# Cross-engine ordering in the fused attention and convolution kernel: result-tile store accounting on the sync queue, and waits around the shared `ps_p` scratch and the running-maximum tile

A Trainium2 kernel in raw Bass, reviewed for correctness before it was run.

## The reference

~~~python
import numpy as np
import jax
import jax.numpy as jnp
def _softmax(x, axis=-1):
    return jax.nn.softmax(x, axis=axis)
def _gelu(x):
    return jax.nn.gelu(x, approximate=True)
def _silu(x):
    return jax.nn.silu(x)
def _sigmoid(x):
    return jax.nn.sigmoid(x)
def _layernorm(x, axis=-1, eps=1e-5):
    m = jnp.mean(x, axis=axis, keepdims=True)
    v = jnp.var(x, axis=axis, keepdims=True)
    return (x - m) / jnp.sqrt(v + eps)
def _scatter_add(tgt, idx, src, axis=0):
    return tgt.at[idx].add(src)
def _segment_sum(src, seg, n):
    return jax.ops.segment_sum(src, seg, n)
kernel_name = 'mk_conv_seq_d1_conv_nchw256_136b67'
def setup_inputs(seed: int = 0):
    np.random.seed(seed)
    _w = jnp.asarray
    def _rec_inputs():
        import jax
        import jax.numpy as jnp
        _gk = jax.random.key(seed)
        x = -0.0002928 + 1 * jax.random.normal(jax.random.fold_in(_gk, 1), (4, 256, 64, 64), jnp.float32)
        return x
    x = _rec_inputs()
    def _L0_conv_setup():
        import jax, jax.numpy as jnp
        import numpy as np
        B, C, H, W = (4, 256, 64, 64)
        CK = C // 8
        key = jax.random.key(seed)
        ks = jax.random.split(key, 9)
        s = 0.02
        return {'x': jax.random.normal(ks[0], (B, C, H, W), dtype=jnp.float32), 'Wq': jax.random.normal(ks[1], (CK, C), dtype=jnp.float32) * s, 'bq': jnp.zeros((CK,), dtype=jnp.float32), 'Wk': jax.random.normal(ks[2], (CK, C), dtype=jnp.float32) * s, 'bk': jnp.zeros((CK,), dtype=jnp.float32), 'Wv': jax.random.normal(ks[3], (C, C), dtype=jnp.float32) * s, 'bv': jnp.zeros((C,), dtype=jnp.float32), 'gamma': jnp.asarray(0.01, dtype=jnp.float32), 'Wf': jax.random.normal(ks[4], (C, 2 * C), dtype=jnp.float32) * s, 'bf': jnp.zeros((C,), dtype=jnp.float32)}
    _L0_conv_all = _L0_conv_setup()
    _L0_conv_in = {k: v for k, v in _L0_conv_all.items() if k in ('Wq', 'bq', 'Wk', 'bk', 'Wv', 'bv', 'gamma', 'Wf', 'bf', )}
    del _L0_conv_all
    return {
        "x": x,
        "L0_conv_Wq": _L0_conv_in["Wq"],
        "L0_conv_bq": _L0_conv_in["bq"],
        "L0_conv_Wk": _L0_conv_in["Wk"],
        "L0_conv_bk": _L0_conv_in["bk"],
        "L0_conv_Wv": _L0_conv_in["Wv"],
        "L0_conv_bv": _L0_conv_in["bv"],
        "L0_conv_gamma": _L0_conv_in["gamma"],
        "L0_conv_Wf": _L0_conv_in["Wf"],
        "L0_conv_bf": _L0_conv_in["bf"],
    }
def reference(x, L0_conv_Wq, L0_conv_bq, L0_conv_Wk, L0_conv_bk, L0_conv_Wv, L0_conv_bv, L0_conv_gamma, L0_conv_Wf, L0_conv_bf):
    import jax
    import jax.numpy as jnp
    def _L0_conv_ref(x, Wq, bq, Wk, bk, Wv, bv, gamma, Wf, bf):
        import jax, jax.numpy as jnp
        import numpy as np
        B, C, H, W = (4, 256, 64, 64)
        CK = C // 8
        b, c, h, w = x.shape
        n = h * w
        xf = x.reshape(b, c, n)
        q = jnp.einsum('oc,bcn->bon', Wq, xf) + bq[None, :, None]
        k = jnp.einsum('oc,bcn->bon', Wk, xf) + bk[None, :, None]
        v = jnp.einsum('oc,bcn->bon', Wv, xf) + bv[None, :, None]
        d_k = q.shape[1]
        att = jnp.einsum('bdi,bdj->bij', q, k) / jnp.sqrt(jnp.asarray(d_k, x.dtype))
        att = jax.nn.softmax(att, axis=-1)
        out = jnp.einsum('bcj,bij->bci', v, att).reshape(b, c, h, w)
        out = gamma * out
        cat = jnp.concatenate([out, x], axis=1)
        fused = jnp.einsum('oc,bchw->bohw', Wf, cat) + bf[None, :, None, None]
        return fused
    def _gn(v, G=32, eps=1e-5):
        B_, C_, H_, W_ = v.shape
        g = v.reshape(B_, G, C_ // G, H_, W_)
        m = jnp.mean(g, axis=(2, 3, 4), keepdims=True)
        s = jnp.var(g, axis=(2, 3, 4), keepdims=True)
        return ((g - m) / jnp.sqrt(s + eps)).reshape(v.shape)
    def _ln_c(v, eps=1e-6):
        m = jnp.mean(v, axis=1, keepdims=True)
        s = jnp.var(v, axis=1, keepdims=True)
        return (v - m) / jnp.sqrt(s + eps)
    def _ln_t(v, eps=1e-5):
        m = jnp.mean(v, axis=-1, keepdims=True)
        s = jnp.var(v, axis=-1, keepdims=True)
        return (v - m) / jnp.sqrt(s + eps)
    def _to_tokens(v):
        B_, C_, H_, W_ = v.shape
        return v.reshape(B_, C_, H_ * W_).transpose(0, 2, 1)
    def _from_tokens(t, like):
        B_, C_, H_, W_ = like.shape
        return t.transpose(0, 2, 1).reshape(B_, C_, H_, W_)
    x = _L0_conv_ref(x, L0_conv_Wq, L0_conv_bq, L0_conv_Wk, L0_conv_bk, L0_conv_Wv, L0_conv_bv, L0_conv_gamma, L0_conv_Wf, L0_conv_bf)
    return x
_drawn_inputs = setup_inputs
def setup_inputs(seed=0):
    import zlib
    import numpy as np
    out = dict(_drawn_inputs(seed))
    spreads = {'L0_conv_bq': (0.0, 2.0),
     'L0_conv_bk': (0.0, 2.0),
     'L0_conv_bv': (0.0, 2.0),
     'L0_conv_bf': (0.0, 0.1)}
    factors = {'L0_conv_Wq': 25.934, 'L0_conv_Wk': 25.584, 'L0_conv_Wv': 25.517}
    for name, (base, spread) in spreads.items():
        noise = np.random.default_rng([zlib.crc32(name.encode()), seed]).standard_normal(out[name].shape)
        drawn = base * np.exp(spread * noise) if base else spread * noise
        out[name] = jnp.asarray(drawn.astype(out[name].dtype))
    for name, factor in factors.items():
        out[name] = (out[name] * factor).astype(out[name].dtype)
    return out
~~~

## The kernel before

This version failed with a data race:

~~~text
RaceCondition: Single-core race (core 0)
WRITE(ps_p) without proper synchronization with prior op READ(ps_p) which is Activation instruction #94, but this WRITE is only synchronized with Activation instructions through #93.
Prior Instruction I-6147 : ACT Activation wait:S[conv_stored1]>=112 out=[dt.float32@conv_st_set+512:[[1024, 128], [1, 512]]] in=[dt.float32@ps_p_set+512:[[1024, 128], [1, 512]], dt.float32@bias_set+1:[[2, 128], [1, 1]], 1, 0] func=ActivationFunctionType.Identity  update:S[conv_done]++1
Current Instruction I-6150 : ACT Activation out=[dt.float32@ps_p_set:[[1024, 128], [1, 1024]]] in=[dt.float32@raw_set:[[12288, 128], [1, 1024]], 0, 0.1767766952966369, 0] func=ActivationFunctionType.Exp  update:S[p_done]++1
~~~

~~~python
import concourse.bass as bass
from concourse import mybir
from contextlib import ExitStack
F32 = mybir.dt.float32
F32R = mybir.dt.float32r
ALU = mybir.AluOpType
ACT = mybir.ActivationFunctionType
AX_X = mybir.AxisListType.X
P = 128
W = 512
def attention_conv(nc, x, wkqT, wv, wf1T, wf2T, vectors, out):
    IMAGES, C_IN, N = x.shape
    CK = wkqT.shape[1] // 2
    VECTORS = vectors.shape[1]
    KT = C_IN // P
    CHUNKS = N // W
    JT = N // P
    JC = W // P
    I = 256
    BLOCKS = N // I
    IT = I // P
    JQ = 4
    QUADS = JT // JQ
    STEPS = BLOCKS * QUADS
    SLOTS = 12
    AHEAD = 12
    HALVES = 2 * STEPS
    BANKS = 3
    CV = C_IN + 2
    OUTS = 3
    R3 = 3 * CK
    SCALE = float(CK) ** -0.5
    assert C_IN == KT * P == 2 * P and R3 == 96 and CHUNKS == 8 and BLOCKS == 16 and QUADS == 8 and OUTS == 3
    BETWEEN = {4: 8, 5: 9, 6: 10, 7: 11}
    MADE = {q: k for k, q in enumerate((0, 1, 2, 3, 8, 4, 9, 5, 10, 6, 7, 11))}
    USES = [len(range(r, BLOCKS, OUTS)) for r in range(OUTS)]
    x_v = x.rearrange("b (k p) n -> b p k n", p=P)
    out_v = out.rearrange("b (k p) n -> b p k n", p=P)
    conv_d = nc.dram_tensor("conv_d", (IMAGES, C_IN, N), F32, kind="Internal").ap()
    conv_v = conv_d.rearrange("b (k p) n -> b p k n", p=P)
    with ExitStack() as ctx:
        def sb(name, shape, dt):
            return ctx.enter_context(nc.sbuf_tensor(name, shape, dt))
        def sem(name):
            return ctx.enter_context(nc.semaphore(name))
        keys = sb("keys", [R3, N], F32R)
        queries = sb("queries", [R3, N], F32R)
        val_hi = sb("val_hi", [P, JT, CV], F32R)
        val_lo = sb("val_lo", [P, JT, C_IN], F32R)
        raw = sb("raw", [P, SLOTS, JQ, I], F32)
        hi = sb("hi", [P, 2, JQ * I], F32R)
        lo = sb("lo", [P, 2, JQ * I], F32R)
        xf = sb("xf", [P, 2, KT, W], F32)
        conv_st = sb("conv_st", [P, KT, W], F32)
        result = sb("result", [P, OUTS, KT, I], F32)
        o_norm = sb("o_norm", [P, IT, C_IN], F32)
        top = sb("top", [P, 2, JQ, I], F32)
        top_m = sb("top_m", [P, OUTS, I], F32)
        top_j = sb("top_j", [P, I], F32)
        top_col = sb("top_col", [P, IT], F32)
        top_wide = sb("top_wide", [P, IT, P], F32)
        inv = sb("inv", [P, IT], F32)
        ident = sb("ident", [P, P], F32)
        wvf_hi = sb("wvf_hi", [P, KT, C_IN], F32R)
        wvf_lo = sb("wvf_lo", [P, KT, C_IN], F32R)
        wf2_hi = sb("wf2_hi", [P, KT, C_IN], F32R)
        wf2_lo = sb("wf2_lo", [P, KT, C_IN], F32R)
        wkq_hi = sb("wkq_hi", [P, KT, 4, CK], F32R)
        wkq_lo = sb("wkq_lo", [P, KT, 4, CK], F32R)
        kq = sb("kq", [P, W], F32R)
        place_k = sb("place_k", [P, R3], F32R)
        place_q = sb("place_q", [P, R3], F32R)
        vec = sb("vec", [P, VECTORS], F32)
        bias = sb("bias", [P, KT], F32)
        bv_c, bf_c, gam = vec[:, 0:KT], vec[:, KT:2 * KT], vec[:, 2 * KT:2 * KT + 1]
        bkq = vec[:, 2 * KT + 1:2 * KT + 2]
        wv_raw = raw[:, 8, 0:2]
        wf1_raw = raw[:, 8, 2:4]
        wf2_raw = raw[:, 9, 0:2]
        wkq_raw = raw[:, 9, 2, 0:KT * 2 * CK].rearrange("p (k n) -> p k n", k=KT)
        ps_s = ctx.enter_context(nc.psum_tensor("ps_s", [P, BANKS, 2, I], F32))
        ps_p = ctx.enter_context(nc.psum_tensor("ps_p", [P, 2, W], F32))
        ps_t = ctx.enter_context(nc.psum_tensor("ps_t", [P, W], F32))
        ps_o = ctx.enter_context(nc.psum_tensor("ps_o", [P, 2, W], F32))
        wkq_loaded, wvf_loaded, wf2_loaded = sem("wkq_loaded"), sem("wvf_loaded"), sem("wf2_loaded")
        vec_loaded = sem("vec_loaded")
        wkq_hi_done, wf2_hi_done, wvf_hi_done = sem("wkq_hi_done"), sem("wf2_hi_done"), sem("wvf_hi_done")
        wkq_split, wf2_split, wvf_split = sem("wkq_split"), sem("wf2_split"), sem("wvf_split")
        wvf_ready, id_zeroed, id_made, ones_done = sem("wvf_ready"), sem("id_zeroed"), sem("id_made"), sem("ones_done")
        x_loaded = [sem(f"x_loaded{i}") for i in range(2)]
        x_hi_done, x_split = sem("x_hi_done"), sem("x_split")
        kq_ready, kq_hi_done, kq_split = sem("kq_ready"), sem("kq_hi_done"), sem("kq_split")
        k_placed, q_placed, k_out, q_out = sem("k_placed"), sem("q_placed"), sem("k_out"), sem("q_out")
        conv_ready, conv_done = sem("conv_ready"), sem("conv_done")
        conv_stored = [sem(f"conv_stored{i}") for i in range(2)]
        v_ready, v_hi_done, v_free = sem("v_ready"), sem("v_hi_done"), sem("v_free")
        s_ready, raw_done, max_done = sem("s_ready"), sem("raw_done"), sem("max_done")
        top_j_done, top_t_ready, top_col_done = sem("top_j_done"), sem("top_t_ready"), sem("top_col_done")
        top_wide_done, m_ready = sem("top_wide_done"), sem("m_ready")
        m_done, sub0_done = sem("m_done"), sem("sub0_done")
        sub_done, hi_done, p_done, lo_done, pv_done = (
            sem("sub_done"), sem("hi_done"), sem("p_done"), sem("lo_done"), sem("pv_done"))
        o_half_ready = sem("o_half_ready")
        inv_done, o_scaled, o_turned, finished = sem("inv_done"), sem("o_scaled"), sem("o_turned"), sem("finished")
        conv_loaded = [sem(f"conv_loaded{i}") for i in range(OUTS)]
        stored = [sem(f"stored{i}") for i in range(OUTS)]
        def span(c):
            return slice(c * W, (c + 1) * W)
        def snap(eng, value):
            return value if isinstance(value, int) else eng.snap(value)
        def images(eng, project, attend, finish_last):
            def project_image(b, first):
                for c in range(CHUNKS):
                    project(b, c, first)
            def attend_image(b, last_image):
                attend(b, 0, 0, last_image)
                with eng.Fori(0, 4) as t:
                    for k in range(1, 4):
                        attend(b, t * 3 + k, k % 3, last_image)
                for n in range(13, BLOCKS):
                    attend(b, n, n % 3, last_image)
            project_image(0, True)
            with eng.Fori(0, IMAGES - 1) as b:
                attend_image(b, False)
                project_image(b + 1, False)
            attend_image(IMAGES - 1, True)
            finish_last(IMAGES)
        block = ctx.enter_context(nc.Block())
        @block.sync
        def _(sp):
            def load_x(b, c):
                sp.dma_start(xf[:, c % 2], x_v[bass.ds(b, 1), :, :, span(c)].rearrange(
                    "b p k n -> p (b k) n")).then_inc(x_loaded[c % 2], 16)
            def store_conv(b, c):
                for ot in range(KT):
                    sp.wait_ge(conv_done, b * (2 * CHUNKS) + (2 * c + ot + 1))
                    sp.dma_start(conv_v[bass.ds(b, 1), :, ot, span(c)].rearrange("b p n -> p (b n)"),
                                 conv_st[:, ot]).then_inc(conv_stored[ot], 16)
            def load_conv(b, n):
                sp.dma_start(result[:, n % OUTS], conv_v[bass.ds(b, 1), :, :, n * I:(n + 1) * I].rearrange(
                    "b p k n -> p (b k) n")).then_inc(conv_loaded[n % OUTS], 16)
            def store(b, n):
                sp.wait_ge(finished, b * BLOCKS + (n + 1))
                sp.dma_start(out_v[bass.ds(b, 1), :, :, n * I:(n + 1) * I].rearrange("b p k n -> p (b k) n"),
                             result[:, n % OUTS]).then_inc(stored[n % OUTS], 16)
            def project_image(b):
                for c in range(CHUNKS):
                    if c + 2 < CHUNKS:
                        sp.wait_ge(x_split, b * CHUNKS + (c + 1))
                        load_x(b, c + 2)
                    store_conv(b, c)
            def attend_image(b, last_image):
                if not last_image:
                    for c in range(2):
                        sp.wait_ge(x_split, b * CHUNKS + (CHUNKS - 1 + c))
                        load_x(b + 1, c)
                for i in range(2):
                    sp.wait_ge(conv_stored[i], b * (16 * CHUNKS) + 16 * CHUNKS)
                for n in range(OUTS):
                    load_conv(b, n)
                all_stored = [snap(sp, b * (16 * uses) + 16 * uses) for uses in USES]
                for n in range(BLOCKS):
                    store(b, n)
                    if n + OUTS < BLOCKS:
                        sp.wait_ge(stored[n % OUTS], b * (16 * USES[n % OUTS]) + 16 * (n // OUTS + 1))
                        load_conv(b, n + OUTS)
                for i in range(OUTS):
                    sp.wait_ge(stored[i], all_stored[i])
            load_x(0, 0)
            sp.dma_start(vec[:], vectors).then_inc(vec_loaded, 16)
            sp.dma_start(wf2_raw, wf2T.rearrange("(k p) n -> p k n", p=P)).then_inc(wf2_loaded, 16)
            sp.dma_start(wv_raw, wv.rearrange("(k p) n -> p k n", p=P)).then_inc(wvf_loaded, 16)
            sp.dma_start(wf1_raw, wf1T.rearrange("(k p) n -> p k n", p=P)).then_inc(wvf_loaded, 16)
            load_x(0, 1)
            project_image(0)
            with sp.Fori(0, IMAGES - 1) as b:
                attend_image(b, False)
                project_image(b + 1)
            attend_image(IMAGES - 1, True)
        @block.tensor
        def _(pe):
            def fold_weights():
                pe.wait_ge(wvf_loaded, 32)
                pe.wait_ge(vec_loaded, 16)
                for ct in range(KT):
                    for k in range(KT):
                        nc.tensor.matmul(ps_o[:, ct, 0:C_IN], wv_raw[:, k, ct * P:(ct + 1) * P], wf1_raw[:, k, :],
                                         start=(k == 0), stop=(k == KT - 1))
                for ot in range(KT):
                    for k in range(KT):
                        last = nc.tensor.matmul(ps_s[:, 0, ot, 0:1], wf1_raw[:, k, ot * P:(ot + 1) * P], bv_c[:, k:k + 1],
                                                start=(k == 0), stop=(k == KT - 1))
                last.then_inc(wvf_ready, 1)
            def product3(dst, a_hi, a_lo, b_hi, b_lo, halfway=None):
                terms = [(a, b, k) for k in range(KT) for a, b in ((a_hi, b_hi), (a_hi, b_lo), (a_lo, b_hi))]
                for i, (a, b, k) in enumerate(terms):
                    if i == len(terms) // 2 and halfway:
                        halfway()
                    last = nc.tensor.matmul(dst, a(k), b(k), start=(i == 0), stop=(i == len(terms) - 1))
                return last
            def x_hi(c):
                return hi[:, c % 2].rearrange("p (k n) -> p k n", k=KT)
            def x_lo(c):
                return lo[:, c % 2].rearrange("p (k n) -> p k n", k=KT)
            def scores(base, made, bank, jq, n):
                for half in range(2):
                    h = 2 * made + half
                    if not isinstance(h, int) or h >= BANKS:
                        pe.wait_ge(max_done, base + (h - 2))
                    for jl in range(2):
                        j = jq * JQ + 2 * half + jl
                        last = nc.tensor.matmul(ps_s[:, (bank + half) % BANKS, jl], keys[:, j * P:(j + 1) * P],
                                                queries[:, bass.ds(n * I, I)], start=True, stop=True)
                    last.then_inc(s_ready, 1)
            def turn_top(B, done):
                if done is not None:
                    pe.wait_ge(finished, done)
                pe.wait_ge(top_j_done, B + 1)
                for i in range(IT):
                    last = nc.tensor.transpose(ps_t[:, i * P:(i + 1) * P], top_j[:, i * P:(i + 1) * P], ident[:])
                last.then_inc(top_t_ready, 1)
            def spread_top(B):
                pe.wait_ge(top_wide_done, B + 1)
                for i in range(IT):
                    last = nc.tensor.transpose(ps_t[:, I + i * P:I + (i + 1) * P], top_wide[:, i], ident[:])
                last.then_inc(m_ready, 1)
            def turn_out(B):
                pe.wait_ge(o_scaled, B * IT)
                for i in range(IT):
                    for k in range(KT):
                        last = nc.tensor.transpose(ps_t[:, k * I + i * P:k * I + (i + 1) * P],
                                                   o_norm[:, i, k * P:(k + 1) * P], ident[:])
                last.then_inc(o_turned, 1)
            def project(b, c, first):
                C = snap(pe, b * CHUNKS + c)
                start = first and c == 0
                finishing = not first and c == 0
                last_chunk = c == CHUNKS - 1
                def project_kq(c, C):
                    pe.wait_ge(x_split, C + 1)
                    product3(ps_p[:, 0], lambda k: wkq_hi[:, k], lambda k: wkq_lo[:, k],
                             lambda k: x_hi(c)[:, k, :], lambda k: x_lo(c)[:, k, :]).then_inc(kq_ready, 1)
                def place_kq():
                    pe.wait_ge(kq_split, C + 1)
                    nc.tensor.matmul(ps_p[0:R3, 0], place_k[:], kq[:], start=True, stop=True).then_inc(k_placed, 1)
                    if not start:
                        pe.wait_ge(conv_done, C * 2)
                    nc.tensor.matmul(ps_p[0:R3, 1], place_q[:], kq[:], start=True, stop=True).then_inc(q_placed, 1)
                def convolve(dst, ot, halfway=None):
                    product3(dst, lambda k: wf2_hi[:, k, ot * P:(ot + 1) * P],
                             lambda k: wf2_lo[:, k, ot * P:(ot + 1) * P],
                             lambda k: x_hi(c)[:, k, :], lambda k: x_lo(c)[:, k, :], halfway).then_inc(conv_ready, 1)
                def project_values(j):
                    if j % 2 == 0:
                        pe.wait_ge(v_free, C * 2 + (j // 2 + 1))
                    last = product3(ps_o[:, j // 2, (j % 2) * C_IN:(j % 2 + 1) * C_IN],
                                    lambda k: x_hi(c)[:, k, j * P:(j + 1) * P], lambda k: x_lo(c)[:, k, j * P:(j + 1) * P],
                                    lambda k: wvf_hi[:, k], lambda k: wvf_lo[:, k])
                    if j % 2:
                        last.then_inc(v_ready, 1)
                def early_scores(q):
                    scores(b * HALVES, MADE[q], 2 * MADE[q] % BANKS, q % QUADS, q // QUADS)
                if last_chunk:
                    place_kq()
                    project_values(0)
                    pe.wait_ge(k_out, C + 1)
                    early_scores(c)
                    project_values(1)
                    convolve(ps_p[:, 0], 0)
                    project_values(2)
                    project_values(3)
                    turn_top(b * BLOCKS, None)
                    early_scores(BETWEEN[c])
                    pe.wait_ge(q_out, C + 1)
                    convolve(ps_p[:, 1], 1, lambda: spread_top(b * BLOCKS))
                    return
                if start:
                    pe.wait_ge(wkq_split, 1)
                elif finishing:
                    pe.wait_ge(lo_done, b * STEPS)
                else:
                    pe.wait_ge(k_out, C)
                project_kq(c, C)
                if start:
                    fold_weights()
                    pe.wait_ge(wvf_split, 1)
                    pe.wait_ge(ones_done, 1)
                if finishing:
                    turn_out(b * BLOCKS)
                project_values(0)
                project_values(1)
                if start:
                    pe.wait_ge(wf2_split, 1)
                elif finishing:
                    pe.wait_ge(finished, b * BLOCKS)
                else:
                    pe.wait_ge(conv_done, C * 2)
                convolve(ps_t[:], 0, place_kq)
                project_values(2)
                project_values(3)
                pe.wait_ge(k_out, C + 1)
                if c == CHUNKS - 2:
                    project_kq(c + 1, C + 1)
                if c in BETWEEN:
                    early_scores(BETWEEN[c])
                pe.wait_ge(q_out, C + 1)
                convolve(ps_p[:, 1], 1)
                early_scores(c)
            def attend(b, n, r, last_image):
                B = snap(pe, b * BLOCKS + n)
                Q = snap(pe, B * QUADS)
                H = snap(pe, Q * 2)
                first, last_block = isinstance(n, int) and n == 0, isinstance(n, int) and n == BLOCKS - 1
                def scores_ahead(t):
                    if isinstance(n, int) and n * QUADS + t + AHEAD >= STEPS:
                        return
                    a = t + AHEAD
                    for half in range(2):
                        pe.wait_ge(max_done, H + (2 * a + half - 2))
                        for jl in range(2):
                            j = a % QUADS * JQ + 2 * half + jl
                            last = nc.tensor.matmul(ps_s[:, (2 * (QUADS * r + a) + half) % BANKS, jl],
                                                    keys[:, j * P:(j + 1) * P],
                                                    queries[:, bass.ds((n + a // QUADS) * I, I)], start=True, stop=True)
                        last.then_inc(s_ready, 1)
                def values(t, i, v, p, width, opens, closes):
                    for jl in range(JQ):
                        j = t * JQ + jl
                        last = nc.tensor.matmul(ps_o[:, i, 0:width], p[:, t % 2, jl * I + i * P:jl * I + (i + 1) * P],
                                                v[:, j, 0:width], start=opens and jl == 0, stop=closes and jl == JQ - 1,
                                                skip_group_check=True)
                    return last
                def lead(t, i):
                    if t == 0:
                        if first:
                            pe.wait_ge(v_free, b * (2 * CHUNKS) + (2 * CHUNKS + 1 + i))
                        else:
                            pe.wait_ge(o_scaled, B * IT + (i + 1 - IT))
                    values(t, i, val_hi, hi, CV, t == 0, False)
                    values(t, i, val_lo, hi, C_IN, False, False)
                def trail(t, i):
                    last = values(t, i, val_hi, lo, CV, False, t == QUADS - 1)
                    if i == IT - 1:
                        last.then_inc(pv_done, 1)
                    elif t == QUADS - 1:
                        last.then_inc(o_half_ready, 1)
                for t in range(QUADS):
                    pe.wait_ge(hi_done, Q + (t + 1))
                    lead(t, 0)
                    if t == 0:
                        scores_ahead(t)
                        pe.wait_ge(lo_done, Q + (t + 1))
                        trail(t, 0)
                        lead(t, 1)
                        trail(t, 1)
                    elif t == QUADS - 1:
                        pe.wait_ge(lo_done, Q + (t + 1))
                        trail(t, 0)
                        scores_ahead(t)
                        lead(t, 1)
                        trail(t, 1)
                    else:
                        lead(t, 1)
                        if t == 1 and not first:
                            pe.wait_ge(m_done, B + 1)
                            turn_out(B)
                        if t == 5 and not last_block:
                            spread_top(B + 1)
                        scores_ahead(t)
                        pe.wait_ge(lo_done, Q + (t + 1))
                        trail(t, 0)
                        trail(t, 1)
                        if t == 4 and not last_block:
                            turn_top(B + 1, None if first else B)
            def finish_last(b):
                turn_out(b * BLOCKS)
            images(pe, project, attend, finish_last)
        @block.scalar
        def _(act):
            act.dma_start(wkq_raw, wkqT.rearrange("(k p) n -> p k n", p=P)).then_inc(wkq_loaded, 16)
            act.wait_ge(id_made, 1)
            nc.scalar.activation(inv[:, 0:1], ident[:, 0:1], ACT.Exp)
            act.wait_ge(wkq_loaded, 16)
            nc.scalar.activation(wkq_hi[:].rearrange("p k (r u) c -> p k r (u c)", r=2),
                                 wkq_raw.unsqueeze(2).broadcast_to((P, KT, 2, 2 * CK)), ACT.Copy).then_inc(wkq_hi_done, 1)
            def split_x(b, c):
                act.wait_ge(x_loaded[c % 2], b * (8 * CHUNKS) + 16 * (c // 2 + 1))
                nc.scalar.activation(hi[:, c % 2], xf[:, c % 2].rearrange("p k n -> p (k n)"),
                                     ACT.Copy).then_inc(x_hi_done, 1)
            def keep_scores(base, made, bank, slot):
                for half in range(2):
                    act.wait_ge(s_ready, base + (2 * made + half + 1))
                    nc.scalar.activation(raw[:, slot, 2 * half:2 * half + 2], ps_s[:, (bank + half) % BANKS],
                                         ACT.Copy).then_inc(raw_done, 1)
            def keep_top(B, r):
                act.wait_ge(m_ready, B + 1)
                nc.scalar.activation(top_m[:, r], ps_t[:, I:2 * I], ACT.Copy).then_inc(m_done, 1)
            def project(b, c, first):
                C = snap(act, b * CHUNKS + c)
                start = first and c == 0
                finishing = not first and c == 0
                last_chunk = c == CHUNKS - 1
                def kq_hi(C):
                    act.wait_ge(kq_ready, C + 1)
                    nc.scalar.activation(kq[:], ps_p[:, 0], ACT.Identity, bias=bkq).then_inc(kq_hi_done, 1)
                def keys_out():
                    act.wait_ge(k_placed, C + 1)
                    nc.scalar.activation(keys[:, span(c)], ps_p[0:R3, 0], ACT.Copy).then_inc(k_out, 1)
                def queries_out():
                    act.wait_ge(q_placed, C + 1)
                    nc.scalar.activation(queries[:, span(c)], ps_p[0:R3, 1], ACT.Copy).then_inc(q_out, 1)
                def conv_out(src, ot):
                    act.wait_ge(conv_ready, C * 2 + (ot + 1))
                    if not start:
                        act.wait_ge(conv_stored[ot], C * 16)
                    nc.scalar.activation(conv_st[:, ot], src, ACT.Identity, bias=bias[:, ot:ot + 1]).then_inc(conv_done, 1)
                def values_out(h):
                    act.wait_ge(v_ready, C * 2 + (h + 1))
                    nc.scalar.activation(val_hi[:, c * JC + 2 * h:c * JC + 2 * h + 2, 0:C_IN],
                                         ps_o[:, h].rearrange("p (j c) -> p j c", j=2), ACT.Copy).then_inc(v_hi_done, 1)
                def early_scores(q):
                    keep_scores(b * HALVES, MADE[q], 2 * MADE[q] % BANKS, q)
                if last_chunk:
                    keys_out()
                    queries_out()
                    early_scores(c)
                    values_out(0)
                    conv_out(ps_p[:, 0], 0)
                    values_out(1)
                    early_scores(BETWEEN[c])
                    keep_top(b * BLOCKS, 0)
                    conv_out(ps_p[:, 1], 1)
                    act.wait_ge(sub0_done, b + 1)
                    exponentials(b * STEPS, 0, 0)
                    return
                if start:
                    split_x(0, 0)
                    act.wait_ge(wf2_loaded, 16)
                    nc.scalar.activation(wf2_hi[:], wf2_raw, ACT.Copy).then_inc(wf2_hi_done, 1)
                    act.wait_ge(vec_loaded, 16)
                kq_hi(C)
                if start:
                    act.wait_ge(wvf_ready, 1)
                    nc.scalar.activation(wvf_hi[:], ps_o[:, :, 0:C_IN], ACT.Copy, scale=gam).then_inc(wvf_hi_done, 1)
                    act.wait_ge(wvf_split, 1)
                if finishing:
                    act.wait_ge(pv_done, b * STEPS)
                elif not start:
                    act.wait_ge(conv_ready, C * 2)
                split_x(b, c + 1)
                values_out(0)
                keys_out()
                queries_out()
                conv_out(ps_t[:], 0)
                values_out(1)
                if c == CHUNKS - 2:
                    kq_hi(C + 1)
                if c in BETWEEN:
                    early_scores(BETWEEN[c])
                conv_out(ps_p[:, 1], 1)
                early_scores(c)
            def exponentials(Q, t, slot):
                p = t % 2
                nc.scalar.activation(hi[:, p], raw[:, slot].rearrange("p j i -> p (j i)"), ACT.Exp,
                                     scale=SCALE).then_inc(hi_done, 1)
                if not (isinstance(Q, int) and Q + t == 0):
                    act.wait_ge(lo_done, Q + t)
                nc.scalar.activation(ps_p[:].rearrange("p h n -> p (h n)"), raw[:, slot].rearrange("p j i -> p (j i)"),
                                     ACT.Exp, scale=SCALE).then_inc(p_done, 1)
            def attend(b, n, r, last_image):
                B = snap(act, b * BLOCKS + n)
                Q = snap(act, B * QUADS)
                H = snap(act, Q * 2)
                first, last_block = isinstance(n, int) and n == 0, isinstance(n, int) and n == BLOCKS - 1
                for t in range(QUADS):
                    if t < QUADS - 1 or not last_block:
                        if first and t == 0:
                            act.wait_ge(conv_ready, b * (2 * CHUNKS) + 2 * CHUNKS)
                        else:
                            act.wait_ge(pv_done, Q + t)
                        act.wait_ge(sub_done, Q + (t + 2))
                        exponentials(Q, t + 1, (QUADS * r + t + 1) % SLOTS)
                    elif not last_image:
                        act.wait_ge(pv_done, Q + t)
                        split_x(b + 1, 0)
                    if t == 5 and not last_block:
                        keep_top(B + 1, (r + 1) % OUTS)
                    if not (isinstance(n, int) and n * QUADS + t + AHEAD >= STEPS):
                        keep_scores(H, t + AHEAD, 2 * (QUADS * r + t + AHEAD) % BANKS, (QUADS * r + t) % SLOTS)
            images(act, project, attend, lambda b: None)
        @block.vector
        def _(dve):
            nc.vector.memset(val_hi[:, :, C_IN:CV].bitcast(F32), 1.0).then_inc(ones_done, 1)
            dve.wait_ge(wkq_hi_done, 1)
            nc.vector.tensor_tensor(wkq_lo[:].rearrange("p k (r u) c -> p k r (u c)", r=2),
                                    wkq_raw.unsqueeze(2).broadcast_to((P, KT, 2, 2 * CK)),
                                    wkq_hi[:].bitcast(F32).rearrange("p k (r u) c -> p k r (u c)", r=2),
                                    ALU.subtract).then_inc(wkq_split, 1)
            def setup_constants():
                for g, (from_k, from_q) in enumerate([(0, 1), (0, 3), (2, 1)]):
                    s = slice(g * CK, (g + 1) * CK)
                    nc.vector.tensor_copy(place_k[:, s], ident[:, from_k * CK:(from_k + 1) * CK])
                    nc.vector.tensor_copy(place_q[:, s], ident[:, from_q * CK:(from_q + 1) * CK])
            def setup_wf2():
                dve.wait_ge(wf2_hi_done, 1)
                nc.vector.tensor_tensor(wf2_lo[:], wf2_raw, wf2_hi[:].bitcast(F32), ALU.subtract).then_inc(wf2_split, 1)
            def setup_values():
                dve.wait_ge(wvf_hi_done, 1)
                nc.vector.scalar_tensor_tensor(wvf_lo[:], ps_o[:, :, 0:C_IN], gam, wvf_hi[:].bitcast(F32),
                                               ALU.mult, ALU.subtract)
                nc.vector.scalar_tensor_tensor(bias[:], ps_s[:, 0, 0:KT, 0], gam, bf_c, ALU.mult, ALU.add).then_inc(wvf_split, 1)
            dve.sem_inc(v_free, 2)
            def split_x(C, c):
                dve.wait_ge(x_hi_done, C + 1)
                nc.vector.tensor_tensor(lo[:, c % 2], xf[:, c % 2].rearrange("p k n -> p (k n)"), hi[:, c % 2].bitcast(F32),
                                        ALU.subtract).then_inc(x_split, 1)
            def fold_scores(base, made, bank, old, new):
                for half in range(2):
                    h = 2 * made + half
                    j2 = slice(2 * half, 2 * half + 2)
                    scores = ps_s[:, (bank + half) % BANKS]
                    dve.wait_ge(raw_done, base + (h + 1))
                    if old is None:
                        nc.vector.tensor_copy(top[:, new, j2], scores).then_inc(max_done, 1)
                    else:
                        dve.wait_ge(max_done, base + (h - 1))
                        nc.vector.tensor_tensor(top[:, new, j2], scores, top[:, old, j2], ALU.max).then_inc(max_done, 1)
            def reduce_top(folded):
                dve.wait_ge(max_done, folded)
                nc.vector.tensor_reduce(top_j[:].unsqueeze(2), top[:, 0].rearrange("p j i -> p i j"), AX_X,
                                        ALU.max).then_inc(top_j_done, 1)
            def widen_top(B):
                dve.wait_ge(top_t_ready, B + 1)
                turned = ps_t[:, 0:I].rearrange("p (i j) -> p i j", i=IT)
                nc.vector.tensor_reduce(top_col[:].unsqueeze(2), turned, AX_X, ALU.max).then_inc(top_col_done, 1)
                dve.wait_ge(top_col_done, B + 1)
                nc.vector.tensor_tensor(top_wide[:], turned, top_col[:].unsqueeze(2).broadcast_to((P, IT, P)),
                                        ALU.max).then_inc(top_wide_done, 1)
            def subtract_first(B):
                dve.wait_ge(m_done, B + 1)
                nc.vector.tensor_tensor(raw[:, 0], raw[:, 0], top_m[:, 0].unsqueeze(1).broadcast_to((P, JQ, I)),
                                        ALU.subtract).then_inc(sub0_done, 1)
            def split_p(Q, t):
                dve.wait_ge(p_done, Q + (t + 1))
                nc.vector.tensor_tensor(lo[:, t % 2], ps_p[:].rearrange("p h n -> p (h n)"), hi[:, t % 2].bitcast(F32),
                                        ALU.subtract).then_inc(lo_done, 1)
            def normalise(B, i, first=False):
                if i == 0:
                    dve.wait_ge(o_half_ready, B + 1)
                else:
                    dve.wait_ge(pv_done, B * QUADS + QUADS)
                nc.vector.reciprocal(inv[:, i:i + 1], ps_o[:, i, C_IN:C_IN + 1]).then_inc(inv_done, 1)
                dve.wait_ge(inv_done, B * IT + (i + 1))
                if i == 0 and not first:
                    dve.wait_ge(o_turned, B)
                nc.vector.tensor_scalar(o_norm[:, i], ps_o[:, i, 0:C_IN], inv[:, i:i + 1], None,
                                        ALU.mult).then_inc(o_scaled, 1)
            def add_conv(B, r, loaded):
                dve.wait_ge(o_turned, B + 1)
                dve.wait_ge(conv_loaded[r], loaded)
                nc.vector.tensor_tensor(result[:, r], ps_t[:].rearrange("p (k n) -> p k n", k=KT), result[:, r],
                                        ALU.add).then_inc(finished, 1)
            def finish_image(b):
                normalise(b * BLOCKS - 1, 1)
                add_conv(b * BLOCKS - 1, 0, b * (16 * USES[0]))
            def project(b, c, first):
                C = snap(dve, b * CHUNKS + c)
                start = first and c == 0
                finishing = not first and c == 0
                last_chunk = c == CHUNKS - 1
                def kq_lo(C):
                    dve.wait_ge(kq_hi_done, C + 1)
                    tail = kq[2 * CK:4 * CK]
                    nc.vector.scalar_tensor_tensor(tail, ps_p[2 * CK:4 * CK, 0], bkq[2 * CK:4 * CK], tail.bitcast(F32),
                                                   ALU.add, ALU.subtract).then_inc(kq_split, 1)
                def values_lo(h):
                    dve.wait_ge(v_hi_done, C * 2 + (h + 1))
                    j2 = slice(c * JC + 2 * h, c * JC + 2 * h + 2)
                    nc.vector.tensor_tensor(val_lo[:, j2, :], ps_o[:, h].rearrange("p (j c) -> p j c", j=2),
                                            val_hi[:, j2, 0:C_IN].bitcast(F32), ALU.subtract).then_inc(v_free, 1)
                def early_scores(q):
                    fold_scores(b * HALVES, MADE[q], 2 * MADE[q] % BANKS, None if q % QUADS == 0 else q // QUADS, q // QUADS)
                if last_chunk:
                    early_scores(c)
                    values_lo(0)
                    reduce_top(b * HALVES + 2 * MADE[c] + 2)
                    values_lo(1)
                    widen_top(b * BLOCKS)
                    early_scores(BETWEEN[c])
                    subtract_first(b * BLOCKS)
                    split_p(b * STEPS, 0)
                    return
                if start:
                    split_x(0, 0)
                    setup_wf2()
                    dve.wait_ge(id_made, 1)
                    setup_constants()
                if finishing:
                    normalise(b * BLOCKS - 1, 1)
                kq_lo(C)
                if start:
                    setup_values()
                if finishing:
                    add_conv(b * BLOCKS - 1, 0, b * (16 * USES[0]))
                split_x(C + 1, c + 1)
                values_lo(0)
                values_lo(1)
                if c == CHUNKS - 2:
                    kq_lo(C + 1)
                if c in BETWEEN:
                    early_scores(BETWEEN[c])
                early_scores(c)
            def attend(b, n, r, last_image):
                B = snap(dve, b * BLOCKS + n)
                Q = snap(dve, B * QUADS)
                H = snap(dve, Q * 2)
                first, last_block = isinstance(n, int) and n == 0, isinstance(n, int) and n == BLOCKS - 1
                for t in range(QUADS):
                    if t == 0 and not first:
                        normalise(B - 1, 1)
                    if t == 2 and not first:
                        before = (r + OUTS - 1) % OUTS
                        use = (n - 1) // OUTS if isinstance(n, int) else (n - 1 - before) // OUTS
                        add_conv(B - 1, before, b * (16 * USES[before]) + (use * 16 + 16))
                    if t == 4 and not last_block:
                        reduce_top(H + 2 * 2 * QUADS)
                    if t == 5 and not last_block:
                        widen_top(B + 1)
                    if t == QUADS - 1:
                        normalise(B, 0, first)
                    if t < QUADS - 1 or not last_block:
                        split_p(Q, t + 1)
                    elif not last_image:
                        split_x(snap(dve, b * CHUNKS + CHUNKS), 0)
                    if not (isinstance(n, int) and n * QUADS + t + AHEAD >= STEPS):
                        q = (t + AHEAD) % QUADS
                        old = None if q == 0 else 1 if first and t == 0 else 0
                        fold_scores(H, t + AHEAD, 2 * (QUADS * r + t + AHEAD) % BANKS, old, 0)
            images(dve, project, attend, finish_image)
        @block.gpsimd
        def _(pool):
            nc.gpsimd.memset(ident[:], 0.0).then_inc(id_zeroed, 1)
            pool.wait_ge(id_zeroed, 1)
            nc.gpsimd.affine_select(out=ident[:], in_=ident[:], compare_op=ALU.not_equal, fill=1.0, base=0,
                                    pattern=[[-1, P]], channel_multiplier=1).then_inc(id_made, 1)
            def subtract_top(r, slot):
                nc.gpsimd.tensor_tensor(raw[:, slot], raw[:, slot], top_m[:, r].unsqueeze(1).broadcast_to((P, JQ, I)),
                                        ALU.subtract).then_inc(sub_done, 1)
            def project(b, c, first):
                if c == CHUNKS - 1:
                    pool.wait_ge(m_done, b * BLOCKS + 1)
                    pool.sem_inc(sub_done, 1)
                    subtract_top(0, 1)
            def attend(b, n, r, last_image):
                B = snap(pool, b * BLOCKS + n)
                last_block = isinstance(n, int) and n == BLOCKS - 1
                for t in range(QUADS):
                    slot = (QUADS * r + t + 2) % SLOTS
                    if t < QUADS - 2:
                        subtract_top(r, slot)
                    elif not last_block:
                        if t == QUADS - 2:
                            pool.wait_ge(m_done, B + 2)
                        subtract_top((r + 1) % OUTS, slot)
            images(pool, project, attend, lambda b: None)
def kernel(**inputs):
    import numpy as np
    import concourse.bacc as bacc
    from concourse.bass_utils import run_bass_kernel_spmd
    x = np.asarray(inputs["x"])
    images, c, h, w = x.shape
    arg = {name.removeprefix("L0_conv_"): np.asarray(a) for name, a in inputs.items()}
    vectors = np.zeros((P, 2 * (c // P) + 2), np.float32)
    vectors[:, 0:c // P] = arg["bv"].reshape(-1, P).T
    vectors[:, c // P:2 * (c // P)] = arg["bf"].reshape(-1, P).T
    vectors[:, -2] = arg["gamma"]
    vectors[:, -1] = np.concatenate([arg["bk"], arg["bq"], arg["bk"], arg["bq"]])
    arrays = {
        "x": x.reshape(images, c, h * w),
        "wkqT": np.concatenate([arg["Wk"], arg["Wq"]]).T,
        "wv": arg["Wv"],
        "wf1T": arg["Wf"][:, :c].T, "wf2T": arg["Wf"][:, c:].T,
        "vectors": vectors,
    }
    arrays = {name: np.ascontiguousarray(a) for name, a in arrays.items()}
    nc = bacc.Bacc("TRN2", target_bir_lowering=False, num_devices=1)
    args = [nc.dram_tensor(name, a.shape, mybir.dt.from_np(a.dtype), kind="ExternalInput").ap()
            for name, a in arrays.items()]
    out = nc.dram_tensor("out", (images, c, h * w), F32, kind="ExternalOutput").ap()
    attention_conv(nc, *args, out)
    result = run_bass_kernel_spmd(nc, [arrays], core_ids=[0])
    return result.results[0]["out"].reshape(images, c, h, w)
~~~

## The change

The change orders the first softmax exponential of an image behind the last convolution evacuation that reads `ps_p`, which the detector had reported. It likewise orders the overwrite of the running maximum `top[:, 0]` behind the reduction that reads it. The wait for a free `result` slot moves into `load_conv`, and each `stored` semaphore is primed with 16 so that one formula serves every image. The sync engine then no longer drains all stores at the end of each image, only once at the end of the kernel.

~~~diff
--- before.py
+++ after.py
@@ -136,8 +136,9 @@
                     sp.wait_ge(conv_done, b * (2 * CHUNKS) + (2 * c + ot + 1))
                     sp.dma_start(conv_v[bass.ds(b, 1), :, ot, span(c)].rearrange("b p n -> p (b n)"),
                                  conv_st[:, ot]).then_inc(conv_stored[ot], 16)
             def load_conv(b, n):
+                sp.wait_ge(stored[n % OUTS], b * (16 * USES[n % OUTS]) + 16 * (n // OUTS + 1))
                 sp.dma_start(result[:, n % OUTS], conv_v[bass.ds(b, 1), :, :, n * I:(n + 1) * I].rearrange(
                     "b p k n -> p (b k) n")).then_inc(conv_loaded[n % OUTS], 16)
             def store(b, n):
                 sp.wait_ge(finished, b * BLOCKS + (n + 1))
@@ -157,16 +158,14 @@
                 for i in range(2):
                     sp.wait_ge(conv_stored[i], b * (16 * CHUNKS) + 16 * CHUNKS)
                 for n in range(OUTS):
                     load_conv(b, n)
-                all_stored = [snap(sp, b * (16 * uses) + 16 * uses) for uses in USES]
                 for n in range(BLOCKS):
                     store(b, n)
                     if n + OUTS < BLOCKS:
-                        sp.wait_ge(stored[n % OUTS], b * (16 * USES[n % OUTS]) + 16 * (n // OUTS + 1))
                         load_conv(b, n + OUTS)
-                for i in range(OUTS):
-                    sp.wait_ge(stored[i], all_stored[i])
+            for i in range(OUTS):
+                sp.sem_inc(stored[i], 16)
             load_x(0, 0)
             sp.dma_start(vec[:], vectors).then_inc(vec_loaded, 16)
             sp.dma_start(wf2_raw, wf2T.rearrange("(k p) n -> p k n", p=P)).then_inc(wf2_loaded, 16)
             sp.dma_start(wv_raw, wv.rearrange("(k p) n -> p k n", p=P)).then_inc(wvf_loaded, 16)
@@ -176,8 +175,10 @@
             with sp.Fori(0, IMAGES - 1) as b:
                 attend_image(b, False)
                 project_image(b + 1)
             attend_image(IMAGES - 1, True)
+            for i in range(OUTS):
+                sp.wait_ge(stored[i], IMAGES * (16 * USES[i]) + 16)
         @block.tensor
         def _(pe):
             def fold_weights():
                 pe.wait_ge(wvf_loaded, 32)
@@ -429,8 +430,9 @@
                     values_out(1)
                     early_scores(BETWEEN[c])
                     keep_top(b * BLOCKS, 0)
                     conv_out(ps_p[:, 1], 1)
+                    act.wait_ge(conv_done, C * 2 + 2)
                     act.wait_ge(sub0_done, b + 1)
                     exponentials(b * STEPS, 0, 0)
                     return
                 if start:
@@ -634,8 +636,10 @@
                         split_x(snap(dve, b * CHUNKS + CHUNKS), 0)
                     if not (isinstance(n, int) and n * QUADS + t + AHEAD >= STEPS):
                         q = (t + AHEAD) % QUADS
                         old = None if q == 0 else 1 if first and t == 0 else 0
+                        if q == 0:
+                            dve.wait_ge(top_j_done, B + 2)
                         fold_scores(H, t + AHEAD, 2 * (QUADS * r + t + AHEAD) % BANKS, old, 0)
             images(dve, project, attend, finish_image)
         @block.gpsimd
         def _(pool):
~~~

## The check

The check is the build for the chip, then a run in the instruction-level simulator with its race detector on. The run must end, and the outputs must be finite and agree with the reference within bounds. The ways it can end:

A. it passes
B. a data race: two accesses to the same memory (SBUF, PSUM or DRAM) that nothing orders, a PSUM bank conflict among them
C. a semaphore race: a wait that different increments can meet, or an increment or clear that is not ordered with a wait and can change what the wait sees
D. deadlock or hang: instructions wait on each other for ever, whether the build finds the cycle, the simulator stops, or the run times out
E. NaN or inf turns up in an output or on the way
F. wrong values: finite, but they differ from the reference by more than the check allows
G. a read of memory that was never written or still holds another tile's data, or an access out of bounds
H. the build refuses the kernel: no space, an operand or instruction that the hardware rules do not allow, or a check of the builder such as low-precision accumulation
I. the chip stops the program with an error

## The review, before the run

**Reported race on `ps_p`.** `conv_out(ps_p[:, 1], 1)` reads bank 1, and `exponentials(b * STEPS, 0, 0)` then writes both banks from the same engine.
- `conv_done` rises by two per chunk, so after this evacuation it equals `C * 2 + 2`. That is exactly the new `act.wait_ge(conv_done, C * 2 + 2)`.
- ACT itself issues the producer earlier, so the wait cannot block for ever.
- Older readers are covered. `kq_lo` reaches ACT through `kq_split`, PE and `k_placed`; previous-image `split_p` reads are covered by `lo_done >= Q + t`.

**`top[:, 0]`.** `(t + 12) % 8 == 0` only at t = 4, where `reduce_top` has just been issued.
- `top_j_done` gets one increment in projection and one per block 0..14. After this reduction it is `b*16 + n + 2 = B + 2`, matching the wait.
- Blocks 14 and 15 skip the fold at t = 4 (14*8+4+12 = 128), so no wait lacks its increment.
- In the first block at t = 0 the fold reads `top[:, 1]` and writes `top[:, 0]`. The earlier reduction is ordered because `widen_top` waited on `top_t_ready`, which PE raises after `top_j_done`.
- The next image's q = 0 fold is ordered through `turn_top`, `s_ready` and `raw_done`.

**`stored` and `result`.** The primer makes the value 16 + 96b (or 80b) + 16 per store already completed in this image.
- `load_conv(b, n)` needs `n // 3` prior stores, so `16 * (n // OUTS + 1)` is right. `load_conv(0, 3)` needs 32, the primer plus `store(0, 0)`.
- `load_conv(b + 1, 0)` needs all six stores of slot 0, which replaces the removed drain.
- No two stores on one semaphore overlap: a `load_conv` wait separates them, across images too.
- Final values are 16 + 4*96 = 400 and 16 + 4*80 = 336, equal to the last waits.
- The primer precedes every store in SP program order, so each wait has one possible set of increments.
- The Trainium skill, "DMA: Bandwidth & Descriptors", advises a dedicated DMA semaphore that is zero at first use. This one holds 16. The arithmetic stays in multiples of 16, but this is the most unusual part of the edit.

**Attention code the earlier run never reached.**
- `raw` slot reuse: `keep_scores` overwrites slot s after `exponentials(Q, t + 1)` waited `lo_done >= Q + t + 1`, which covers both Exp reads of s.
- `hi`: `pv_done >= Q + t` retires the readers of step t - 1. Block 0 uses `conv_ready` for x chunk 7. `lo` follows through `p_done`.
- `ps_s`: half h waits for `h - 2` folds, freeing bank h % 3. DVE reads a bank only after `raw_done`, so ACT and DVE do not share it.
- `ps_t`: `turn_top` waits `finished`, `spread_top` waits `top_wide_done`, and `turn_out` waits `m_done`. In block 0, `hi_done` comes after `keep_top`.
- `ps_o`: `v_free` reaches 16b+17 and 16b+18 for the two banks, then `o_scaled` takes over.
- `inv` and `o_norm`: `o_half_ready`/`pv_done` carry the old `o_scaled`, and `o_turned >= B` frees `o_norm`.
- `sub_done`: one primer, one Pool subtraction in projection, 120 + 6 in attention, 128 per image.
- `top_m`: three slots, and earlier users have retired through `sub_done`.

**Image boundary.** Block 15 finishes inside chunk 0 of the next image. That needs only x chunk 0, loaded with chunk 1 at the start of attention. SP blocked in `store(b, 15)` therefore starves nobody. `project_kq` waits `lo_done`, `turn_out` waits `o_scaled`, and `convolve(ps_t[:], 0, place_kq)` waits `finished`.

**Shapes and numerics.** These are unchanged. The maximum is subtracted before Exp, the ones column gives the denominator, and 258 columns fit one bank. No new tile or uninitialised read appears.

Least trust: the same-engine reuse hazards in attention, and the primed `stored` semaphore. Each traced path closes.

A 0.79, B 0.09, C 0.04, D 0.02, E 0.01, F 0.02, G 0.01, H 0.01, I 0.01

Forecast: A

## The result

The version passed the check. It also gave the right result on a Trainium2 chip.

## Why

**`ps_p` before the first exponential.** The earlier version shows this place failing. The detector named a read of `ps_p` by an ACT Identity that updates `conv_done`, then an ACT Exp writing `ps_p`, ordered only through the instruction before that read. Both are on ACT, so issue order alone did not count.

The read is `conv_out(ps_p[:, 1], 1)`. It increments `conv_done`, which rises by two per chunk, so it stands at `C * 2 + 2` when that read has completed. The new `act.wait_ge(conv_done, C * 2 + 2)` waits for exactly that count. Its producer is earlier in ACT order and its store slot is freed by SP, so the wait can be met. A wait for `C * 2 + 1` would be met by the bank 0 evacuation and would leave the reported pair open (not run).

**`top[:, 0]` at t = 4.** `reduce_top` reads `top[:, 0]`, and in the same trip `fold_scores` with `old` None copies new scores over it. `raw_done` does not order the two. Those scores come from `scores_ahead(t)`, which PE issues before the `turn_top` that waits for `top_j_done`.

The new `dve.wait_ge(top_j_done, B + 2)` does order them. Each image gives one increment in projection and one per block 0 to 14. After block n's reduction the count is b*16 + 1 + (n + 1), which is B + 2. A wait for `B + 1` would already be met before that reduction (not run).

Blocks 14 and 15 skip this fold, since 14*8 + 4 + 12 = 128 equals `STEPS`. Block 15, which makes no reduction, therefore never reaches the wait.

**`result` slots without the per-image drain.** `load_conv` now waits for `b * (16 * USES[n % OUTS]) + 16 * (n // OUTS + 1)`. With `USES` equal to 6, 5, 5, each image adds 96, 80 and 80. The primer `sp.sem_inc(stored[i], 16)` lets the first load of each slot pass with no store behind it.

`load_conv(0, 3)` needs 32, the primer plus `store(0, 0)`. `load_conv(1, 0)` needs 112, the primer plus all six stores of slot 0. That replaces the removed drain.

Without the primer, `load_conv(0, 0)` would wait for 16. It stands before `store(0, 0)` in SP order, and SP alone issues the stores, so SP would wait on its own later instruction (not run).

At most one store per semaphore is in flight, because the next store to a slot stands after a `load_conv` wait for the previous one. This keeps the partial counts of two DMAs from mixing. The final waits, 400 and 336, are exactly primer plus four images of stores.

**Image boundary.** SP sits in `store(b, 15)` until block 15 is added in chunk 0 of the next image. That addition needs x chunk 0 only, and `attend_image` loads it, with chunk 1, before its first `load_conv`. Dropping the drain removes waits and adds none there.

**What is not settled.** The earlier run stopped at its first race, so no run shows whether the `top` overlap would have been reported next. No run leaves out one of the three edits. The pass does not tell how close the values came to the bounds.

## On a chip

The pass rests on the simulator's ordering and its race detector. The Trainium skill, "PSUM — Partial Sum Buffer", says that on silicon a same-bank, same-quadrant overlap of two engines raises an error and spoils data, so the semaphores that keep PE, ACT and DVE apart matter there too. The Trainium skill, "DMA: Bandwidth & Descriptors", also says that a DMA semaphore must be 0 at first DMA use, and the primer of 16 departs from that rule. The chip run gave the right result, but the number of runs and the timings met are not shown, so it does not show that priming a DMA semaphore is safe in general.

## The review in hindsight

The forecast was right. The deciding steps were the counts: "exactly the new `act.wait_ge(conv_done, C * 2 + 2)`", "`b*16 + n + 2 = B + 2`, matching the wait", and 400 and 336 for the final `stored` values. Checking that blocks 14 and 15 skip the t = 4 fold closed one way the new DVE wait could have hung.

One path was counted but not ordered. The review lists the `sub_done` increments, yet does not say what orders Pool's read of `raw` after ACT's write, since Pool never waits for `raw_done`. The code closes it: `reduce_top` waits for `max_done`, which follows `raw_done`. From there `top_j_done`, `top_t_ready`, `top_wide_done` and `m_ready` lead to `m_done`, on which Pool waits.

For the next image's overwrite of `top[:, 0]`, the review argued through `turn_top`, `s_ready` and `raw_done`. The shorter proof is on DVE itself: `widen_top` waits for `top_t_ready`, which PE raises after `top_j_done`.

## What to carry to other kernels

When a race report names two instructions of one engine, give the later one a wait on the earlier one's own completion count, and derive that count from increments per trip. Then look for the same shape elsewhere, because the run stopped at the first report. When a drain gives way to a primed semaphore, check the first use, a reuse within a trip, the first use of the next trip and the final wait with real numbers, and check that the partial counts of two DMAs on one semaphore cannot mix, as here, where only one store per semaphore is in flight.
